# A change to a kernel

A Trainium2 kernel in raw Bass. Each change is traced through the code before it is run; then its result is given, and at the end why.

## The inputs

From the reference program:

~~~python
kernel_name = 'mk_sandwich_d1_jaxref_r4_64e541'
~~~

The reference program's inputs, by name, type and shape:

~~~text
L0_attn_x: float32 [2, 2048, 256]
L0_attn_Wq: float32 [256, 256]
L0_attn_Wk: float32 [256, 256]
L0_attn_Wv: float32 [256, 256]
L0_attn_Wo: float32 [256, 256]
L0_attn_q_norm_w: float32 [16]
L0_attn_k_norm_w: float32 [16]
L0_ffn_w1_w: float32 [1024, 256]
L0_ffn_w1_s: float32 [1024]
L0_ffn_w2_w: float32 [1024, 256]
L0_ffn_w2_s: float32 [1024]
L0_ffn_h1_w: float32 [1024, 1024]
L0_ffn_h1_s: float32 [1024]
L0_ffn_h2_w: float32 [1024, 1024]
L0_ffn_h2_s: float32 [1024]
L0_ffn_w3_w: float32 [256, 1024]
L0_ffn_w3_s: float32 [256]
~~~

## The kernel

This version passes the check below. Parts that the changes do not touch are left out, as marked.

~~~python
# ... lines 1 to 3 stand in the diff
from concourse import mybir
F32 = mybir.dt.float32
F32R = mybir.dt.float32r
I32 = mybir.dt.int32
ALU = mybir.AluOpType
ACT = mybir.ActivationFunctionType
AX = mybir.AxisListType
P = 128
B, T, D = 2, 2048, 256
H, HD = 16, 16
HID = 1024
NT = B * T // P
TPB = T // P
DC = D // P
HC = HID // P
QH = 4
NU = B * H // QH
QW = 512
NQT = T // QW
KPQ = QW // P
PARTS = 4 * HD
ROWS = PARTS + 1
PAIRS = QH // 2
STRIP = 32
LN_EPS = 1e-5
RMS_EPS = 1e-6
MASKED = -1e30
TG = 4
NG = NT // TG
MAX_SCORE = 40.0
W_CHUNK = 2048
# ... lines 35 to 44 stand in the diff
    def __init__(self, nc, start):
        self.nc, self.at = nc, start
    def __call__(self, name, shape, dt=F32):
        t = self.nc.alloc_sbuf_tensor_at(name, shape, dt, offset=self.at)
        self.at += -(-4 * int(np.prod(shape[1:])) // 32) * 32
        return t
def turn_of(u, i, buffers):
    return (u * NGR + i) % buffers
def at(it, per, n):
    return it * per + n
def wait(eng, sem, value):
    if not isinstance(value, int) or value > 0:
        eng.wait_ge(sem, value)
# ... lines 58 to 60 left out
class Chain:
    def __init__(self, eng, passed, sem, base=0):
        self.eng, self.passed, self.sem, self.base, self.n = eng, passed, sem, base, 0
    def add(self, ins):
        self.n += 1
        ins.then_inc(self.sem, 1)
    def join(self):
        wait_apart(self.eng, self.passed, self.sem, self.base + self.n)
# ... lines 69 to 73 left out
def peeled(eng, n, body):
    body(0, True, False)
    with eng.Fori(1, n - 1) as it:
        body(it, False, False)
    body(n - 1, False, True)
def score_banks():
    out = []
    for qt in reversed(range(NQT)):
        banks, k0 = [], KPQ * qt
        for h in range(QH):
            banks.append(([(k0, h, 0, 512, 0)], [0]))
        for h in range(QH):
            banks.append(([(k0 + 1, h, 128, 384, 0), (k0 + 3, h, 384, 128, 384)], [0, 384]))
        for h in range(2):
            banks.append(([(k0 + 2, h, 256, 256, 0), (k0 + 2, h + 2, 256, 256, 256)], [0, 256]))
        for kb in reversed(range(k0)):
            for h in range(QH):
# ... lines 91 to 122 stand in the diff
    qk_parts = dram("qk_parts", [2, 2, B, H * HD, T])
    v_all = dram("v_all", [NU, P, TPB, QH * STRIP])
    neg_max = dram("neg_max", [B * H, T])
    attn_t = dram("attn_t", [B, H * HD, T])
    with ExitStack() as top:
        g = Shared()
        g.ctx = top
        g.passed = top.enter_context(nc.semaphore("passed"))
        g.k_in = [top.enter_context(nc.semaphore(f"k_in{i}")) for i in range(NQT)]
        g.q_in = [top.enter_context(nc.semaphore(f"q_in{i}")) for i in range(NQT)]
        g.wo_in = top.enter_context(nc.semaphore("wo_in"))
        g.v_in = [top.enter_context(nc.semaphore(f"v_in{i}")) for i in range(NQT)]
        g.psum = top.enter_context(nc.psum_tensor("psum", [P, 8 * QW], F32))
        g.bank = [g.psum[:, i * QW:(i + 1) * QW] for i in range(8)]
        arena = Arena(nc, -(-nc.sbuf_base // 32) * 32)
        g.ident = arena("ident", [P, P])
# ... lines 139 to 150 left out
        work = Arena(nc, work_at)
        g.QT = work("QT", [P, PAIRS, T], F32R)
        g.KT = work("KT", [P, PAIRS, T], F32R)
        g.V = work("V", [P, TPB, QH, STRIP])
        o_at = work.at
        g.o_sb = [work(f"o_sb{i}", [P, QW]) for i in range(2)]
        g.den = work("den", [P, QW])
        g.o_norm = [work(f"o_norm{i}", [P, QW]) for i in range(2)]
# ... lines 159 to 165 stand in the diff
        g.gate = [dense(f"gate{i}", [P, QW]) for i in range(2)]
        g.at_in = dense("at_in", [P, DC, QW])
        assert dense.at == o_at
        g.y = dense("y", [P, TG, D])
        g.ob = dense("ob", [P, TG, D])
        g.S3 = dense("S3", [P, D])
        assert dense.at <= staged_at
        dense.at = staged_at
        g.x_in = dense("x_in", [P, TG, D])
        g.xf = dense("xf", [P, TG, D])
        assert dense.at == probs_at
        g.hb_s = dense("hb_s", [P, 2, HC, QW], F32R)
        g.xfT = dense("xfT", [P, DC, QW])
        assert dense.at == work.at
        g.Wo = dense("Wo", [P, DC, D])
        g.S = dense("S_scales", [P, 4, HC])
# ... lines 182 to 194 left out
        first = prep(nc, g, Arena(nc, weights_at), work_at, Arena(nc, probs_at), Arena(nc, work.at), x, wq, wk, wv, qw, kw, cos, sin,
                     qk_parts, v_all)
        heads = attention(nc, g, x, wo, wffn, w1s, w2s, h1s, h2s, qk_parts, v_all, attn_t, first)
        layers = ffn(nc, g, Arena(nc, weights_at), wffn, w3s, x, qk_parts, v_all, neg_max, attn_t, out, heads)
        with nc.Block() as block:
            @block.sync
            def _(sp):
# ... lines 202 to 206 left out
            def _(pool):
# ... lines 208 to 211 left out
            def _(act):
# ... lines 213 to 217 left out
            def _(pe):
# ... lines 219 to 222 left out
            def _(dve):
# ... lines 224 to 227 left out
def prep(nc, g, low, low_end, middle, high, x, wq, wk, wv, qw, kw, cos, sin, qk_parts, v_all):
    ident, passed, bank = g.ident, g.passed, g.bank
    ctx = g.ctx
    def sem(name):
        return ctx.enter_context(nc.semaphore(name + "_p"))
    hi = low("hi", [P, 2, 4, QW], F32R)
    lo = low("lo", [P, 2, 4, QW], F32R)
    X = middle("X", [P, NPIECE * TG, D])
# ... lines 236 to 249 left out
    S = high("S", [P, TPB, HD // 2])
# ... lines 251 to 263 left out
    p_tq = [bank[6 + i].rearrange("p (c t) -> p c t", t=P) for i in range(2)]
    x_in = [sem(f"x_in{i}") for i in range(NPIECE)]
# ... lines 266 to 279 left out
    xnT_ready = sem("xnT_ready")
# ... lines 281 to 291 left out
    lo_ready = sem("lo_ready")
# ... lines 293 to 297 left out
    def piece_of(it):
        return NQT - 1 - it % NQT
    def batch_of(it):
        return it // NQT
    xv = x.rearrange("(n j p) d -> n p j d", j=TG, p=P)
    def sync(sp):
        def load_x(it):
            sp.dma_start(X[:, it * TG:(it + 1) * TG, :], xv[batch_of(it) * NQT + piece_of(it)]).then_inc(x_in[it], 16)
# ... lines 306 to 314 stand in the diff
        def store_v(it):
            keys = slice(piece_of(it) * KPQ, (piece_of(it) + 1) * KPQ)
            units = slice(batch_of(it) * H // QH, (batch_of(it) + 1) * H // QH)
            sp.wait_ge(v_ready, at(it, TG, TG))
            sp.dma_start(v_all[units].rearrange("u p k e -> p u k e")[:, :, keys],
                         vst[it % 2][:]).then_inc(v_out[it % 2], 16)
        def store_parts(it):
            for part, (buf, ready) in enumerate(((hi, hi_ready), (lo, lo_ready))):
                sp.wait_ge(ready, at(it, TG, TG))
                for qk in range(2):
                    dst = qk_parts[part, qk, batch_of(it)].rearrange("(c p) t -> p c t", p=P)[
                        :, :, piece_of(it) * QW:(piece_of(it) + 1) * QW]
                    sp.dma_start(dst, buf[:, it % 2, 2 * qk:2 * qk + 2, :].bitcast(F32)).then_inc(parts_out[it % 2], 16)
        def load(it):
            sp.wait_ge(parts_out[it % 2], (it // 2 + 1) * 64)
            sp.wait_ge(v_out[it % 2], (it // 2 + 1) * 16)
            load_pair_piece(sp, qk_parts, g.QT, g.KT, 0, piece_of(it), g.q_in[piece_of(it)], g.k_in[piece_of(it)])
            load_v_piece(sp, v_all, g.V, 0, piece_of(it), g.v_in[piece_of(it)])
# ... lines 333 to 340 left out
    def gpsimd(pool):
        pool.memset(ident[:], 0.0).then_inc(ident_ready, 1)
# ... lines 343 to 346 left out
        pool.affine_select(out=ident[:], in_=ident[:], compare_op=ALU.not_equal, fill=1.0, base=0,
                           pattern=[[-1, P]], channel_multiplier=1).then_inc(ident_ready, 1)
        for buf in vst:
            pool.memset(buf[:], 1.0).then_inc(pads_ready, 1)
        for n in range(NTILE):
# ... lines 352 to 356 left out
            wait(pool, tq_ready, n - 1)
# ... lines 358 to 361 left out
    def put_hi(act, n):
        s, it, j = n % 2, n // TG, n % TG
        act.wait_ge(tq_ready, n + 1)
        wait(act, parts_out[it % 2], it // 2 * 64)
        nc.scalar.copy(hi[:, it % 2, :, j * P:(j + 1) * P], p_tq[s]).then_inc(hi_ready, 1)
# ... lines 367 to 418 left out
    def vector(dve):
        step = Chain(dve, passed, dve_step)
        def stats(n, i):
            nc.vector.bn_stats(g_stats[:, i, :], X[:, n * TG + i, :]).then_inc(stat_step, 1)
        def aggregate(n, i0=0, i1=TG):
            wait_apart(dve, passed, stat_step, 2 * n * TG + i0 + i1)
            for i in range(i0, i1):
                nc.vector.bn_aggr(g_mv[:, i, :], g_stats[:, i, :]).then_inc(stat_step, 1)
            wait_apart(dve, passed, stat_step, 2 * n * TG + 2 * i1)
            dve.nop().then_inc(var_ready, 1)
        def factors_of(n, i0, i1, count):
            dve.wait_ge(std_ready, count)
            nc.vector.reciprocal(norm[:, n, 0, i0:i1], g_std[:, i0:i1]).then_inc(rstd_ready, 1)
            wait_apart(dve, passed, rstd_ready, count)
# ... lines 433 to 435 left out
            wait_apart(dve, passed, norm_ready, count)
        def factors(n):
            factors_of(n, 0, TG, n + 2)
        def some_stats(n, i0, i1, landed):
            dve.wait_ge(landed, 16)
            for i in range(i0, i1):
                stats(n, i)
            aggregate(n, i0, i1)
# ... lines 444 to 466 left out
        def put_lo(n):
            s, it, j = n % 2, n // TG, n % TG
            dve.wait_ge(hi_ready, n + 1)
            wait(dve, parts_out[it % 2], it // 2 * 64)
            nc.vector.tensor_tensor(lo[:, it % 2, :, j * P:(j + 1) * P], p_tq[s],
                                    hi[:, it % 2, :, j * P:(j + 1) * P].bitcast(F32),
                                    ALU.subtract).then_inc(lo_ready, 1)
        for n in range(NTILE):
            s, it, j = n % 2, n // TG, n % TG
            if 0 < it < NPIECE - 2:
                if j == 0:
                    dve.wait_ge(x_in[it + 2], 16)
                if j < 2:
                    stats(it + 2, 2 * j)
                    stats(it + 2, 2 * j + 1)
                elif j == 2:
                    aggregate(it + 2)
                else:
# ... lines 485 to 492 stand in the diff
            dve.wait_ge(sq_ready, n + 1)
            wait(dve, rms_ready, n - 1)
            nc.vector.tensor_reduce(ms[:, s, :], sq[:, s, :].rearrange("p (g d) -> p g d", d=HD),
                                    AX.X, ALU.add).then_inc(ms_ready, 1)
            wait(dve, rc_ready, n - 1)
            rotate(nc, p_qk[s], ra[:, s, :], rb[:, s, :], T1[:, pos], T2[:, pos]).then_inc(rb_ready, 1)
            dve.wait_ge(rms_ready, n + 1)
            wait(dve, rd_ready, n - 1)
            nc.vector.reciprocal(ri[:, s, :], rms[:, s, :]).then_inc(ri_ready, 1)
            if n == 0:
                some_stats(1, 0, TG, x_in[1])
# ... lines 504 to 506 left out
        for n in (NTILE - 2, NTILE - 1):
# ... lines 508 to 510 left out
            nc.vector.tensor_copy(hi[:, it % 2, :, j * P:(j + 1) * P], p_tq[s]).then_inc(hi_ready, 1)
            put_lo(n)
    def turn_x(pe, n):
        s = n % 2
        pe.wait_ge(xn_ready, n + 1)
        wait(pe, xnT_ready, n - 1)
        for c in range(DC):
            ins = pe.transpose(p_tp[s][:, c, :], xn[:, s, c * P:(c + 1) * P], ident[:])
        ins.then_inc(xt_ready, 1)
    def turn_qk(pe, n):
        s = n % 2
        pe.wait_ge(rd_ready, n + 1)
        wait(pe, lo_ready, n - 1)
# ... lines 524 to 533 stand in the diff
            s = n % 2
            if 0 < n < NTILE - 1:
                turn_x(pe, n + 1)
            pe.wait_ge(xnT_ready, n + 1)
            wait(pe, rb_ready, n - 1)
            for c in range(DC):
                pe.matmul(p_qk[s], xnT[:, s, c, :], W[:, c, 0:2 * D], start=(c == 0), stop=(c == DC - 1))
            wait(pe, v_ready, n - 1)
            if n == 0:
                pe.wait_ge(w_in[1], 16)
            for c in range(DC):
# ... lines 545 to 550 stand in the diff
    parts = Shared()
    parts.sync, parts.gpsimd, parts.scalar, parts.vector, parts.tensor = sync, gpsimd, scalar, vector, tensor
    parts.turn_qk, parts.n = turn_qk, NTILE
    parts.v_ready, parts.xnT_ready, parts.rb_ready, parts.sq_ready, parts.lo_ready = (
        v_ready, xnT_ready, rb_ready, sq_ready, lo_ready)
    return parts
def rotate(nc, qk, ra, rb, t1, t2):
# ... lines 558 to 560 left out
    for a in range(2):
        ins = nc.vector.tensor_tensor(
            rb4[:, :, :, a * half:(a + 1) * half], qk4[:, :, :, (1 - a) * half:(2 - a) * half],
            t2[:, :, a * half:(a + 1) * half].unsqueeze(2).to_broadcast([P, 2, H, half]), ALU.mult)
    return ins
def load_v_piece(sp, v_all, V, u, piece, landed):
    keys = slice(piece * KPQ, (piece + 1) * KPQ)
    sp.dma_start(V[:, keys], v_all.rearrange("u p k (h e) -> u p k h e", e=STRIP)[u, :, keys]).then_inc(landed, 16)
def load_quad_piece(sp, qk_parts, QT, KT, u, piece, landed):
    b, quad = u // (H // QH), u % (H // QH)
    for side, rows in ((0, (0, 0, 1, 1)), (1, (0, 1, 0, 1))):
# ... lines 572 to 576 left out
def load_pair_piece(sp, qk_parts, QT, KT, u, piece, q_in, k_in):
    b, quad = u // (H // QH), u % (H // QH)
    for side, rows in ((1, (0, 1, 0, 1)), (0, (0, 0, 1, 1))):
        for half in range(2):
            for r, part in enumerate(rows):
# ... lines 582 to 585 left out
                sp.dma_start(dst, src).then_inc((q_in, k_in)[side], 16)
def load_shift(sp, neg_max, QT, u, piece, landed):
    src = neg_max.rearrange("(u o h) t -> u o h t", h=QH, o=1)[u, :, :, piece * QW:(piece + 1) * QW]
    sp.dma_start(QT[4 * HD:ROWS, :, piece * QW:(piece + 1) * QW].bitcast(F32), src).then_inc(landed, 16)
def unbounded_attention(nc, g, s_, qk_parts, v_all, neg_max, attn_t):
    ident, passed, ctx = g.ident, g.passed, g.ctx
    def sem(name):
        return ctx.enter_context(nc.semaphore(name + "_u"))
    QS = s_("QS", [P, QH, T], F32R)
    KS = s_("KS", [P, QH, T], F32R)
    V = s_("V_u", [P, TPB, QH, STRIP])
# ... lines 597 to 605 left out
    p_s = [g.psum[:, i * T:(i + 1) * T] for i in range(2)]
# ... lines 607 to 628 left out
    items = [(qt, kb, h, max(0, kb - KPQ * qt) * P) for qt in range(NQT)
             for kb in [*range(KPQ * qt, KPQ * (qt + 1)), *range(KPQ * qt)] for h in range(QH)]
    NI = len(items)
    cuts = [kb >= KPQ * qt for qt, kb, _, _ in items]
    NCUT = sum(cuts)
    ends = [max(n for n, item in enumerate(items) if item[0] == qt) for qt in range(NQT)]
# ... lines 635 to 689 left out
    def tensor(pe):
        with unbounded(pe):
            pe.wait_ge(consts_r, 2)
            pe.wait_ge(ones_ready, 1)
            with pe.Fori(0, NU) as u:
                pe.wait_ge(loaded, at(u, NLOAD, NLOAD))
                for n in range(NR):
                    h, qb = n // TPB, n % TPB
                    buf = p_s[n % 2]
# ... lines 699 to 712 left out
                for i, (qt, kb, h, q0) in enumerate(items):
# ... lines 714 to 721 left out
                    if kb == KPQ * qt and h == 0:
                        pe.wait_ge(raw_ready, at(u, NQT, qt + 1))
                    pe.matmul(p_out[h * STRIP:(h + 1) * STRIP, q0:QW], V[:, kb, h, :], prob[:, 0:w],
                              start=(kb == KPQ * qt), stop=(kb == (KPQ * qt - 1 if qt else 3)),
                              skip_group_check=True).then_inc(used, 1)
                pe.wait_ge(raw_ready, at(u, NQT, NQT + 1))
    def vector(dve):
        with unbounded(dve):
            dve.wait_ge(consts, 2)
            nc.vector.tensor_copy(future[:], future_f[:]).then_inc(consts_r, 1)
            nc.vector.tensor_copy(ident_r[:], ident[:]).then_inc(consts_r, 1)
            dve.nop().then_inc(mx_ready, 2)
            dve.nop().then_inc(raw_ready, 1)
            dve.nop().then_inc(fin_ready, 1)
            with dve.Fori(0, NU) as u:
# ... lines 737 to 742 left out
                nc.vector.tensor_scalar(neg[:], p_s[0][0:NR, 0:P], -1.0, None, ALU.mult).then_inc(neg_ready, 1)
                dve.wait_ge(neg_out, at(u, 16, 16))
                for qt in range(NQT):
                    dve.wait_ge(used, at(u, NI, ends[qt] + 1))
                    wait_apart(dve, passed, fin_ready, at(u, NQT, qt + 1))
                    nc.vector.tensor_copy(o_raw[:], p_out).then_inc(raw_ready, 1)
                    wait_apart(dve, passed, raw_ready, at(u, NQT, qt + 2))
                    nc.vector.stream_shuffle(o_den[:], o_raw[:], [HD] * STRIP).then_inc(den_ready, 1)
                    wait_apart(dve, passed, den_ready, at(u, NQT, qt + 1))
                    nc.vector.reciprocal(o_den[:], o_den[:]).then_inc(rden_ready, 1)
                    wait_apart(dve, passed, rden_ready, at(u, NQT, qt + 1))
                    dve.wait_ge(fin_out, at(u, NQT * QH * 16, (qt + 1) * QH * 16))
                    nc.vector.tensor_tensor(o_fin[:], o_raw[:], o_den[:], ALU.mult).then_inc(fin_ready, 1)
    parts = Shared()
    parts.sync, parts.gpsimd, parts.scalar, parts.tensor, parts.vector = sync, gpsimd, scalar, tensor, vector
    return parts
def attention(nc, g, x, wo, wffn, w1s, w2s, h1s, h2s, qk_parts, v_all, attn_t, prepared):
    QT, KT, V, q_in, k_in, v_in, passed, bank = g.QT, g.KT, g.V, g.q_in, g.k_in, g.v_in, g.passed, g.bank
    ctx = g.ctx
# ... lines 762 to 768 stand in the diff
    scores_ready = sem("scores_ready")
    probs_ready = sem("probs_ready")
    masked = sem("masked")
    probs_used = sem("probs_used")
    o_copied = sem("o_copied")
    den_ready = sem("den_ready")
    rden_ready = sem("rden_ready")
    o_ready = sem("o_ready")
    o_out = [sem(f"o_out{i}") for i in range(2)]
    NDMA = 8 * 16
    p_flag = p_o[1][0:1, 0:1]
    END = NU - 1
    s_in = sem("s_in")
    at_in = sem("at_in_0")
    x_in = sem("x_in_0")
# ... lines 784 to 797 left out
    def project_tile(pe, j):
# ... lines 799 to 804 left out
        for c in range(DC):
            ins = pe.matmul(y_0(j), g.at_0[:, c, j * P:(j + 1) * P], g.Wo[:, c, :], start=(c == 0), stop=(c == DC - 1))
        ins.then_inc(y_made, 1)
    def turn_pair(pe, b):
        pe.wait_ge(xf_ready, 2 * b + 2)
        if b == 0:
            pe.wait_ge(o_copied, at(END, NQT, 3))
        else:
            pe.wait_ge(xs_ready, 2)
        for j in (0, 1):
            for c in range(DC):
                col = (j * DC + c) * P
                ins = pe.transpose(p_o[0][:, col:col + P], g.xf[:, 2 * b + j, c * P:(c + 1) * P], g.ident[:])
        ins.then_inc(xt_ready, 1)
    def early(pe, i):
        if i == FLAG_AT:
            pe.wait_ge(o_copied, at(END, NQT, 2))
# ... lines 822 to 832 left out
    def mix_pair(dve, step, b):
        pair = slice(2 * b, 2 * b + 2)
# ... lines 835 to 858 left out
    def put_rstd(pool, k):
        b, n = k // 2, k % 2
        pair = slice(2 * b, 2 * b + 2)
# ... lines 862 to 864 left out
    def store_outputs(sp, u, i, load):
        piece = NQT - 1 - i
# ... lines 867 to 870 left out
        for h in range(QH):
            sp.dma_start(attn_t[b].rearrange("(q h d) t -> q h d t", h=QH, d=HD)[
                quad, h, :, piece * QW:(piece + 1) * QW],
                o_norm[i % 2][h * STRIP:h * STRIP + HD, :]).then_inc(o_out[i % 2], 16)
    def load_chunk(sp, chunk):
        sp.dma_start(staged[:], wffn[chunk]).then_inc(w_in, 16)
    def sync(sp):
        for s in range(2):
            sp.nop().then_inc(o_out[s], 64)
# ... lines 880 to 882 left out
        def load_qk(u, piece):
            wait_apart(sp, passed, scores_ready, at(u, NGR, LAST[piece] + 1))
# ... lines 885 to 887 left out
        def body(u, chunks, last):
            for i, piece in enumerate(reversed(range(NQT))):
                if not last:
                    load_qk(u, piece)
                store_o(u, i, not last)
                if i == 0 and chunks > 0:
                    load_weights(2 * u + 1)
                if i == NQT - 1 and chunks > 1:
                    load_weights(2 * u + 2)
        with sp.Fori(0, W_CHUNKS // 2) as u:
            body(u, 2, False)
        body(W_CHUNKS // 2, 0, False)
        assert W_CHUNKS // 2 == END - 2
        for s in range(2):
            sp.wait_ge(o_out[s], (NU // B * NQT // 2 + 1) * 64)
# ... lines 903 to 905 left out
        load_x(sp, g, x, 0, x_in)
        for i, w in enumerate((w1s, w2s, h1s, h2s)):
            sp.dma_start(g.S[:, i, :], w).then_inc(s_in, 16)
        body(END - 1, 0, False)
        for i in range(NQT - 1):
            store_o(END, i, False)
    def sync_end(sp):
        store_outputs(sp, END, NQT - 1, False)
# ... lines 914 to 1037 stand in the diff
            nc.vector.stream_shuffle(den[:], o_sb[i % 2][:], [HD] * STRIP).then_inc(den_ready, 1)
        def invert(u, i):
            dve.wait_ge(den_ready, at(u, NQT, i + 1))
            nc.vector.reciprocal(den[:], den[:]).then_inc(rden_ready, 1)
        def norm_o(u, i):
            dve.wait_ge(rden_ready, at(u, NQT, i + 1))
# ... lines 1044 to 1058 left out
        def body(u, chunks):
            for i in range(NQT):
                copy_o(u, i)
                spread_den(u, i)
                invert(u, i)
                norm_o(u, i)
                if i < chunks:
                    for quarter in range(4):
                        round_weights(2 * u + i, quarter)
# ... lines 1068 to 1072 left out
        nc.vector.tensor_reduce(g.worst[:], g.w_diff[:], AX.X, ALU.max).then_inc(worst_ready, 1)
        body(END - 1, 0)
        put_flag(dve)
        step = Chain(dve, passed, step_m)
# ... lines 1077 to 1097 left out
    parts.o_copied, parts.probs_used = o_copied, probs_used
# ... lines 1099 to 1105 left out
def project(pe, g, banks, y_made):
    for j in range(TG):
        for c in range(DC):
            ins = pe.matmul(banks[j // 2][:, (j % 2) * D:(j % 2 + 1) * D], g.at_in[:, c, j * P:(j + 1) * P],
                            g.Wo[:, c, :], start=(c == 0), stop=(c == DC - 1))
        ins.then_inc(y_made, 1)
def turn_xf(pe, g, banks, xt_ready):
    for j in range(TG):
        for c in range(DC):
            col = ((j % 2) * DC + c) * P
            ins = pe.transpose(banks[j // 2][:, col:col + P], g.xf[:, j, c * P:(c + 1) * P], g.ident[:])
# ... lines 1117 to 1135 left out
def ln_stats(nc, g, step, n, tile, var_ready, j0=0, j1=TG):
# ... lines 1137 to 1144 left out
def ln_apply(nc, g, step, n, tile, out, j0=0, j1=TG):
# ... lines 1146 to 1151 left out
def mix_again(nc, g, x, attn_t, banks, tag):
    passed = g.passed
    def sem(name):
        return g.ctx.enter_context(nc.semaphore(name + tag))
    at_in = sem("at_in")
    x_in = sem("x_in")
    split = sem("split")
    y_made = sem("y_made")
    step_m = sem("step")
# ... lines 1161 to 1180 left out
        step = Chain(dve, passed, step_m)
# ... lines 1182 to 1205 left out
def ffn(nc, g, low, wffn, w3s, x, qk_parts, v_all, neg_max, attn_t, out, heads):
    passed, S, S3, xfT, xs, x2 = g.passed, g.S, g.S3, g.xfT, g.xs, g.x2
    gate, y, ob, temp, ha, hb, ha_s, hb_s = g.gate, g.y, g.ob, g.temp, g.ha, g.hb, g.ha_s, g.hb_s
    N_TEMP = len(temp)
    if True:
        def sem(name):
            return g.ctx.enter_context(nc.semaphore(name + "_ffn"))
        NBK = 6
# ... lines 1214 to 1216 left out
        bank = g.bank[:NBK]
# ... lines 1218 to 1222 left out
        x_in = sem("x_in_f")
# ... lines 1224 to 1248 left out
        def weights(Wx):
            flat = Wx[:].rearrange("p q e -> p (q e)")
            cut, mats = 0, []
            for rows, cols in ((D, HID), (D, HID), (HID, D), (HID, HID), (HID, HID)):
                size = rows // P * cols
# ... lines 1254 to 1256 left out
        def meet(eng):
            eng.nop().then_inc(met, 1)
            eng.wait_ge(met, 5)
        def by_inputs(eng, program, *general):
            eng.wait_ge(heads.fine_ready, 1)
# ... lines 1262 to 1269 left out
        if True:
            def sync(sp):
                sp.nop().then_inc(out_done, 16)
                def store(turn):
                    sp.dma_start(ov[turn], ob[:]).then_inc(out_done, 16)
                def body(it, first, last):
                    if not last:
                        wait_apart(sp, passed, y_made, at(it, TG, TG))
                        load_at(sp, g, attn_t, (it + 2) % NG, at_in)
                    if not first:
                        wait_apart(sp, passed, ob_ready, it)
                        store(it - 1)
                    if not last:
                        wait_apart(sp, passed, step_m, at(it, MIX_STEPS, MIX_X2))
                        load_x(sp, g, x, (it + 2) % NG, x_in)
                        wait_apart(sp, passed, blocks_ready, it + 1)
                        place_blocks(sp, y[:].rearrange("p j d -> p (j d)"), xfT[:], xt_in)
                def end_heads(sp):
                    heads.sync_end(sp)
                    sp.dma_start(S3[:], w3s.partition_broadcast(P)).then_inc(s3_in, 16)
                def program(exact):
                    if not exact:
                        for i in range(W_CHUNKS):
# ... lines 1293 to 1299 stand in the diff
                    if exact:
                        end_heads(sp)
                    peeled(sp, NG, body)
                    for b in range(2):
                        pair = slice(2 * b, 2 * b + 2)
                        sp.wait_ge(ob_ready, NG + b)
                        sp.dma_start(ov[NG - 1, :, pair], ob[:, pair]).then_inc(out_done, 16)
# ... lines 1307 to 1309 left out
                    sp.wait_ge(x_in, NG * 16)
# ... lines 1311 to 1313 left out
            def tensor(pe):
# ... lines 1315 to 1324 left out
                def program(exact):
                    W1, W2, W3, H1, H2 = weights(g.Wr if exact else g.Wf)
                    order = [(p, c) for p in range(2) for c in range(HC - 1)] + [(0, HC - 1), (1, HC - 1)]
# ... lines 1328 to 1330 left out
                    def body(it, first, last):
                        n = 0
                        def use(width, steps, *more):
                            nonlocal n
                            products = (steps,) + more
                            cuts = [range(len(steps) - 2), range(len(steps) - 2, len(steps))] if more else [range(len(steps))]
                            for ks in cuts:
                                for u, product in enumerate(products):
                                    if ks.start == 0:
                                        wait_read(it, n + u - NBK)
                                    for k in ks:
# ... lines 1342 to 1344 left out
                                        ins = pe.matmul(bank[(n + u) % NBK][:, 0:width], w, m, start=(k == 0),
                                                        stop=(k == len(product) - 1))
                                    if ks.stop == len(product):
                                        ins.then_inc(pe_ready, 1)
                            n += len(products)
                        pe.wait_ge(xs_ready, at(it, 2 * DC, 2 * DC))
                        for m in range(HC):
                            for W in (W1, W2):
                                col = slice(m * P, (m + 1) * P)
# ... lines 1354 to 1362 left out
                        for layer, (W, src_s, src) in enumerate(((H1, ha_s, ha), (H2, hb_s, hb))):
# ... lines 1364 to 1366 left out
                            for m in range(HC):
                                col = slice(m * P, (m + 1) * P)
# ... lines 1369 to 1394 left out
                    def body(it, first, last):
                        for m in range(HC):
                            n = 2 * m
                            act.wait_ge(pe_ready, at(it, USES, n + 1))
                            act.wait_ge(h1_ready, at(it, HC, m + 1))
                            nc.scalar.activation(gate[m % 2][:], bank[n % NBK][:], ACT.Silu,
                                                 scale=S[:, 0, m:m + 1]).then_inc(gate_ready, 1)
                        if not first:
                            tail(it - 1)
                        if not last:
                            for k in range(2):
                                act.wait_ge(var_m, at(it, 2, k + 1))
                                nc.scalar.activation(g.sd[:, k], g.mv[:, k, :, 1], ACT.Sqrt).then_inc(std_m, 1)
                        for layer, whole_out in ((2, hb), (3, ha)):
                            for m in range(HC):
                                n = layer * HC + m
                                k = (layer - 1) * HC + m
                                act.wait_ge(pe_ready, at(it, USES, n + 1))
                                if exact:
                                    act.wait_ge(parts_ready, at(it, NPARTS, 2 * k + 2))
                                dst = temp[k % N_TEMP][:] if exact else whole_out[:, m, :]
                                nc.scalar.activation(dst, bank[n % NBK][:], ACT.Gelu,
                                                     scale=S[:, layer, m:m + 1]).then_inc(h23_ready, 1)
# ... lines 1418 to 1572 left out
~~~

## The check

Each version is built for the chip and then run in the instruction-level simulator with its race detector on. The run must end, and the outputs must be finite and agree with the reference within bounds. A version can fail by a data race, a semaphore race, a deadlock, NaN or inf, wrong values, a read of memory that it has not written, or a refusal by the build. The simulator fills memory that was never written with NaN and refuses most reads of bytes that still belong to an earlier tile. The race detector takes semaphore waits and drains, with what follows from them, as order. Queue order serves between TensorE's matmuls and transposes, except in the row-tile case below; on another engine it does not order a compute instruction's write after an earlier compute instruction's read, whatever the distance. It also counts as data races, when nothing orders them, two engines on one PSUM bank and 32-partition quadrant, reads included; two matmuls from different row tiles of one tiling mode into one bank and quadrant; and two Pool instructions in which different Q7 cores both read or both write the same 16 partitions, the cores being counted from each operand's start partition. A wait on an engine's compute instruction covers its earlier compute instructions. Most reads of SBUF or PSUM bytes last written under another tensor's name are refused, padding included.

## Change 1, to the kernel above

~~~diff
--- before.py
+++ after.py
@@ -1,3 +1,4 @@
+import itertools
 from contextlib import ExitStack
 import numpy as np
 import concourse.bass as bass
@@ -35,10 +36,10 @@
 W_CHUNKS = (2 * D * HID + 2 * HID * HID + HID * D) // P // W_CHUNK
 WSTEPS = 12
 NPIECE = B * NQT
-FLAG_AT = 6
-PROJECT_AT = (12, 14, 22, 24)
-TURN_AT = (38, 48)
-WARM = 24
+FLAG_AT = 5
+PROJECT_AT = (9, 11, 15, 16)
+TURN_AT = (25, 30)
+WARM = 26
 class Shared:
     pass
 class Arena:
@@ -91,32 +92,69 @@
                 banks.append(([(kb, h, 0, 512, 0)], []))
         out.append((qt, banks))
     return out
+def score_pairs():
+    out = []
+    for qt, banks in score_banks():
+        banks = [[item + (item[0] >= KPQ * qt,) for item in items] for items, _ in banks]
+        out += [(qt, banks[i:i + 2]) for i in range(0, len(banks), 2)]
+    return out
+def half_of(items, second):
+    out = []
+    for kb, h, q0, w, c, tri in items:
+        c0, c1 = max(c, second * QW // 2), min(c + w, (second + 1) * QW // 2)
+        if c0 < c1:
+            out.append((kb, h, q0 + c0 - c, c1 - c0, c0 - second * QW // 2, tri and c0 == c))
+    return out
+PAIRS_OF_BANKS = score_pairs()
+NTRIPLE = 22
 def score_groups():
+    def placed(p, items, col):
+        return [(p, (kb, h, q0, w, col + c, tri)) for kb, h, q0, w, c, tri in items]
     groups = []
-    for qt, banks in score_banks():
-        assert len(banks) % 2 == 0
-        for i in range(0, len(banks), 2):
-            groups.append((qt, banks[i:i + 2], i == len(banks) - 2))
+    for t in range(NTRIPLE):
+        _, (low, high) = PAIRS_OF_BANKS[3 * t + 1]
+        for second, p in enumerate((3 * t, 3 * t + 2)):
+            _, (first, last) = PAIRS_OF_BANKS[p]
+            groups.append((3, [placed(p, first, 0) + placed(3 * t + 1, half_of(low, second), 3 * QW // 2),
+                               placed(3 * t + 1, half_of(high, second), QW) + placed(p, last, 2 * QW)]))
+    for p in range(3 * NTRIPLE, len(PAIRS_OF_BANKS)):
+        _, (first, last) = PAIRS_OF_BANKS[p]
+        groups.append((2, [placed(p, first, 0), placed(p, last, QW)]))
     return groups
-def in_turn(banks):
-    out = []
-    for k in range(2):
-        for n, (items, _) in enumerate(banks):
-            out += [(n, item) for item in items[k:k + 1]]
+def in_step(queues):
+    queues, work, out = [list(q) for q in queues], [0] * len(queues), []
+    while any(queues):
+        n = min((work[n], n) for n in range(len(queues)) if queues[n])[1]
+        work[n] += queues[n][0][1][3]
+        out.append(queues[n].pop(0))
     return out
-GROUPS = score_groups()
+def value_units():
+    units = []
+    for qt in reversed(range(NQT)):
+        mine = [p for p, pair in enumerate(PAIRS_OF_BANKS) if pair[0] == qt]
+        cuts = [mine[0:2], mine[2:4], mine[4:5]] + [mine[p:p + 2] for p in range(5, len(mine), 2)]
+        units += [(qt, cut, n == 0, n == len(cuts) - 1) for n, cut in enumerate(cuts)]
+    return units
+GROUPS = [(size, in_step(rows)) for size, rows in score_groups()]
+UNITS = value_units()
 NGR = len(GROUPS)
-NPB = 9
-NSB = 3
-LAG = 4
-assert NGR % 2 == 0
-HAS_TRI = [any(tri for _, tri in banks) for _, banks, _ in GROUPS]
+NUN = len(UNITS)
+NPB = 6
+NSB = 2
+LAG = 2
+assert NGR % 2 == 0 and NPB % 2 == 0
+PIECES = [[(i, (n, item)) for i, (_, products) in enumerate(GROUPS) for n, item in products if n in cut]
+          for _, cut, _, _ in UNITS]
+UNIT_GROUP = [max(i for i, _ in pieces) for pieces in PIECES]
+GROUP_UNIT = [max(k for k, pieces in enumerate(PIECES) if any(i == n for n, _ in pieces)) for i in range(NGR)]
+HAS_TRI = [any(item[5] for _, item in products) for _, products in GROUPS]
 NMASK = sum(HAS_TRI)
-FIRST = {}
-for _i, (_qt, _banks, _) in enumerate(GROUPS):
-    for _items, _ in _banks:
-        FIRST.setdefault(_items[0][0] // KPQ, _i)
-LAST = {qt: i for i, (qt, _, ends) in enumerate(GROUPS) if ends}
+IN_GROUP = [({PAIRS_OF_BANKS[p][0] for p, _ in products}, {item[0] // KPQ for _, item in products})
+            for _, products in GROUPS]
+FIRST = {piece: min(i for i in range(NGR) if piece in IN_GROUP[i][1]) for piece in range(NQT)}
+QFIRST = {qt: min(i for i in range(NGR) if qt in IN_GROUP[i][0]) for qt in range(NQT)}
+LAST = {qt: max(i for i in range(NGR) if qt in IN_GROUP[i][0]) for qt in range(NQT)}
+LAST_UNIT = {qt: max(k for k, unit in enumerate(UNITS) if unit[0] == qt) for qt in range(NQT)}
 def build(nc, x, wq, wk, wv, wo, qw, kw, cos, sin, wffn, w1s, w2s, h1s, h2s, w3s, out):
     def dram(name, shape):
         return nc.dram_tensor(name, shape, F32, kind="Internal").ap()
@@ -159,7 +197,7 @@
         staged_at = work.at
         g.staged = work("staged", [P, W_CHUNK])
         probs_at = work.at
-        g.probs = [work(f"probs{i}", [P, 2 * QW]) for i in range(NPB)]
+        g.probs = [work(f"probs{i}", [P, 3 * QW]) for i in range(NPB)]
         dense = Arena(nc, work_at)
         ha_at = dense.at
         g.ha_s = dense("ha_s", [P, 2, HC, QW], F32R)
@@ -306,9 +344,9 @@
         def load_w(j, w):
             sp.dma_start(W[:, :, j * D:(j + 1) * D], w.rearrange("(c p) n -> p c n", p=P)).then_inc(w_in[j // 2], 16)
         sp.dma_start(X[:, 0:1], xv[piece_of(0), :, 0:1]).then_inc(x_first, 16)
-        sp.dma_start(X[:, 1:TG], xv[piece_of(0), :, 1:TG]).then_inc(x_in[0], 16)
         load_w(0, wq)
         load_w(1, wk)
+        sp.dma_start(X[:, 1:TG], xv[piece_of(0), :, 1:TG]).then_inc(x_in[0], 16)
         load_w(2, wv)
         for it in range(1, NPIECE):
             load_x(it)
@@ -485,8 +523,13 @@
                     factors(it + 2)
             if n == 1:
                 factors(1)
+                dve.wait_ge(x_in[2], 16)
+                stats(2, 0)
+                stats(2, 1)
             if n == 2:
-                some_stats(2, 0, TG, x_in[2])
+                stats(2, 2)
+                stats(2, 3)
+                aggregate(2)
             if n == 3:
                 factors(2)
             pos = piece_of(it) * TG + j
@@ -524,10 +567,12 @@
         for c in range(4):
             ins = pe.transpose(p_tq[s][:, c, :], rd[:, s, c * P:(c + 1) * P], ident[:])
         ins.then_inc(tq_ready, 1)
+    def warm_up(pe, times):
+        for _ in range(times):
+            pe.transpose(p_tq[1][:, 0, :], ident[:], ident[:])
     def tensor(pe):
         pe.wait_ge(ident_ready, 2)
-        for _ in range(WARM):
-            pe.transpose(p_tq[1][:, 0, :], ident[:], ident[:])
+        warm_up(pe, WARM)
         turn_x(pe, 0)
         pe.wait_ge(w_in[0], 32)
         for n in range(NTILE):
@@ -545,6 +590,7 @@
                 ins = pe.matmul(p_v[s], xnT[:, s, c, :], W[:, c, 2 * D:3 * D], start=(c == 0), stop=(c == DC - 1))
             ins.then_inc(qkv_ready, 1)
             if n == 0:
+                warm_up(pe, 8)
                 turn_x(pe, 1)
             if n >= 2:
                 turn_qk(pe, n - 2)
@@ -762,7 +808,7 @@
     def sem(name):
         return ctx.enter_context(nc.semaphore(name))
     o_sb, den, o_norm, staged, probs = g.o_sb, g.den, g.o_norm, g.staged, g.probs
-    p_s = [g.psum[:, 2 * QW * i:2 * QW * (i + 1)] for i in range(NSB)]
+    p_s = [g.psum[:, 3 * QW * i:3 * QW * (i + 1)] for i in range(NSB)]
     p_o = [bank[6], bank[7]]
     w_in = sem("w_staged")
     w_step = sem("w_step")
@@ -914,124 +960,124 @@
         for s in range(2):
             sp.wait_ge(o_out[s], (NU * NQT // 2 + 1) * 64)
     def gpsimd(pool):
-        def mask(buf, kinds):
-            b0 = 0
-            while b0 < len(kinds):
-                tri, m = kinds[b0], b0 + 1
-                if len(tri) == 1:
-                    while m < len(kinds) and kinds[m] == tri:
-                        m += 1
-                    v = buf[:, b0 * QW:m * QW].rearrange("p (n c) -> p n c", c=QW)[:, :, 0:P]
-                elif tri:
-                    v = buf[:, b0 * QW:m * QW].rearrange("p (a c) -> p a c", c=P)[
-                        :, 0:tri[1] // P + 1:tri[1] // P, :]
-                if tri:
-                    ins = nc.gpsimd.affine_select(out=v, in_=v, compare_op=ALU.is_ge, fill=0.0, base=0,
-                                                  pattern=[[0, v.shape[1]], [1, P]],
-                                                  channel_multiplier=-1)
-                b0 = m
+        def mask(buf, windows):
+            windows = sorted(windows)
+            while windows:
+                run = windows[:1]
+                for w in windows[1:]:
+                    even = list(itertools.takewhile(windows.__contains__, itertools.count(windows[0], w - windows[0])))
+                    run = max(run, even, key=len)
+                step = run[1] - run[0] if len(run) > 1 else P
+                v = buf.rearrange("p (n c) -> p n c", c=P)[:, run[0] // P:run[-1] // P + 1:step // P, :]
+                ins = nc.gpsimd.affine_select(out=v, in_=v, compare_op=ALU.is_ge, fill=0.0, base=0,
+                                              pattern=[[0, v.shape[1]], [1, P]], channel_multiplier=-1)
+                windows = [w for w in windows if w not in run]
             return ins
         def put_mask(u, i):
             wait_apart(pool, passed, probs_ready, at(u, NGR, i + 1 + NSB))
-            mask(probs[turn_of(u, i, NPB)], [tuple(tri) for _, tri in GROUPS[i][1]]).then_inc(masked, 1)
+            mask(probs[turn_of(u, i, NPB)], [item[4] for _, item in GROUPS[i][1] if item[5]]).then_inc(masked, 1)
         MASKS = [i for i in range(NGR) if HAS_TRI[i]]
         pool.memset(g.ones[:], 1.0).then_inc(ones_ready, 1)
         for u in range(END):
             for i in MASKS:
                 put_mask(u, i)
         for i in MASKS:
-            if i > LAST[NQT - 1] and i == min(k for k in MASKS if k > LAST[NQT - 1]):
+            if i == QFIRST[NQT - 2]:
                 for k in range(4):
                     put_rstd(pool, k)
             put_mask(END, i)
     def scalar(act):
         nc.scalar.activation(g.warm[:], g.ident[:, 0:1], ACT.Exp)
         act.nop().then_inc(probs_ready, NSB)
+        def units_of(n):
+            return n // NGR * NUN + GROUP_UNIT[n % NGR] + 1 if n >= 0 else 0
         def body(u):
-            for i, (qt, banks, ends) in enumerate(GROUPS):
-                n = len(banks) * QW
+            for i, (size, _) in enumerate(GROUPS):
+                n = size * QW
                 act.wait_ge(scores_ready, at(u, NGR, i + 1))
-                act.wait_ge(probs_used, at(u, NGR, i + 1))
+                wait(act, probs_used, units_of(u * NGR + i - NPB))
                 nc.scalar.activation(probs[turn_of(u, i, NPB)][:, 0:n], p_s[turn_of(u, i, NSB)][:, 0:n],
                                      ACT.Exp).then_inc(probs_ready, 1)
         for u in range(NU):
             body(u)
     def tensor(pe):
-        pe.nop().then_inc(probs_used, NPB)
         def scores(u, i):
-            qt, banks, _ = GROUPS[i]
             for piece in range(NQT):
                 if i == FIRST[piece]:
                     pe.wait_ge(k_in[piece], at(u, NDMA, NDMA))
-            if i == 0 or GROUPS[i - 1][0] != qt:
-                pe.wait_ge(q_in[qt], at(u, NDMA, NDMA))
+            for qt in range(NQT):
+                if i == QFIRST[qt]:
+                    pe.wait_ge(q_in[qt], at(u, NDMA, NDMA))
             pe.wait_ge(probs_ready, at(u, NGR, i + 1))
-            for n, (kb, h, q0, w, c) in in_turn(banks):
+            for p, (kb, h, q0, w, c, _) in GROUPS[i][1]:
+                qt = PAIRS_OF_BANKS[p][0]
                 rows = slice((h % 2) * PARTS, (h % 2 + 1) * PARTS)
-                ins = pe.matmul(p_s[turn_of(u, i, NSB)][:, n * QW + c:n * QW + c + w],
+                ins = pe.matmul(p_s[turn_of(u, i, NSB)][:, c:c + w],
                                 KT[rows, h // 2, kb * P:(kb + 1) * P],
                                 QT[rows, h // 2, qt * QW + q0:qt * QW + q0 + w],
                                 start=True, stop=True)
             ins.then_inc(scores_ready, 1)
-        def values(u, i, last=False):
-            qt, banks, ends = GROUPS[i]
+        def values(u, unit):
+            qt, cut, begins, _ = UNITS[unit]
             order = NQT - 1 - qt
-            if i == 0 or GROUPS[i - 1][0] != qt:
+            i = UNIT_GROUP[unit]
+            if begins:
                 pe.wait_ge(o_copied, at(u, NQT, order + 1))
-                if last and order == 1:
+                if u == 0 and unit == 0:
+                    pe.wait_ge(prepared.lo_ready, prepared.n)
+                if u == END and order == 1:
                     pe.wait_ge(y_used, 2)
-                if last and order == 2:
+                if u == END and order == 2:
                     pe.wait_ge(xs_ready, 4)
             if qt == NQT - 1:
-                piece = min(kb for items, _ in banks for kb, *_ in items) // KPQ
+                piece = min(item[0] for _, (_, item) in PIECES[unit]) // KPQ
                 pe.wait_ge(v_in[piece], at(u, 16, 16))
             pe.wait_ge(probs_ready, at(u, NGR, i + 1 + NSB))
-            if HAS_TRI[i]:
-                pe.wait_ge(masked, at(u, NMASK, sum(HAS_TRI[:i + 1])))
-            for n, (items, _) in enumerate(banks):
-                for kb, h, q0, w, c in items:
-                    ins = pe.matmul(p_o[order % 2][h * STRIP:(h + 1) * STRIP, q0:q0 + w],
-                                    V[:, kb, h, :], probs[turn_of(u, i, NPB)][:, n * QW + c:n * QW + c + w],
-                                    start=(kb == KPQ * qt), stop=(kb == (0 if qt else 3)),
-                                    skip_group_check=True)
+            cuts = [group for group, (_, item) in PIECES[unit] if item[5]]
+            if cuts:
+                pe.wait_ge(masked, at(u, NMASK, sum(HAS_TRI[:max(cuts) + 1])))
+            for group, (kb, h, q0, w, c, _) in by_heads(unit):
+                ins = pe.matmul(p_o[order % 2][h * STRIP:(h + 1) * STRIP, q0:q0 + w],
+                                V[:, kb, h, :], probs[turn_of(u, group, NPB)][:, c:c + w],
+                                start=(kb == KPQ * qt), stop=(kb == (0 if qt else 3)),
+                                skip_group_check=True)
             ins.then_inc(probs_used, 1)
-        def body(u, first, last):
-            for i in range(0, NGR, 2):
-                for k in range(i, i + 2):
-                    if k + NSB < NGR:
-                        scores(u, k + NSB)
-                    elif not last:
-                        scores(u + 1, k + NSB - NGR)
-                if first and i == 0:
+        def by_heads(unit):
+            heads_ = [[(group, item) for group, (_, item) in PIECES[unit] if item[1] == h] for h in range(QH)]
+            return in_step(heads_)
+        def body(u):
+            for i in range(NGR):
+                if i + NSB < NGR:
+                    scores(u, i + NSB)
+                elif u < END:
+                    scores(u + 1, i + NSB - NGR)
+                if u == 0 and i == 0:
                     prepared.turn_qk(pe, prepared.n - 1)
-                if first and i == LAG:
-                    pe.wait_ge(prepared.lo_ready, prepared.n)
-                if last:
+                if u == END:
                     early(pe, i)
-                for k in range(i, i + 2):
-                    if k >= LAG:
-                        values(u, k - LAG, last)
-                    elif not first:
-                        values(u - 1, NGR + k - LAG)
+                for v, unit in due(u * NGR + i):
+                    values(v, unit)
+        def due(step):
+            return [(u, k) for u in range(NU) for k, i in enumerate(UNIT_GROUP) if u * NGR + i + LAG == step]
         pe.wait_ge(prepared.v_ready, prepared.n)
+        pe.wait_ge(prepared.xnT_ready, prepared.n)
         scores(0, 0)
-        pe.wait_ge(prepared.xnT_ready, prepared.n)
-        scores(0, 1)
         prepared.turn_qk(pe, prepared.n - 2)
         pe.wait_ge(prepared.rb_ready, prepared.n)
         pe.wait_ge(prepared.sq_ready, prepared.n)
-        scores(0, 2)
-        assert NSB == 3
+        scores(0, 1)
+        assert NSB == 2
         for u in range(NU):
-            body(u, u == 0, u == NU - 1)
-        for i in range(LAG):
-            values(NU - 1, NGR - LAG + i, True)
+            body(u)
+        for step in range(NU * NGR, NU * NGR + LAG):
+            for u, unit in due(step):
+                values(u, unit)
         pe.wait_ge(probs_ready, NU * NGR + NSB)
     def vector(dve):
         dve.nop().then_inc(o_copied, 2)
         dve.nop().then_inc(w_step, WSTEPS)
         def copy_o(u, i):
-            dve.wait_ge(probs_used, at(u, NGR, LAST[NQT - 1 - i] + 1 + NPB))
+            dve.wait_ge(probs_used, at(u, NUN, LAST_UNIT[NQT - 1 - i] + 1))
             nc.vector.tensor_copy(o_sb[i % 2][:], p_o[i % 2]).then_inc(o_copied, 1)
         def spread_den(u, i):
             wait_apart(dve, passed, o_copied, at(u, NQT, i + 1 + 2))
@@ -1293,7 +1339,7 @@
                             sp.dma_start(g.Wf[:, i, :], wffn[i]).then_inc(w_in, 16)
                         sp.wait_ge(w_in, W_CHUNKS * 16)
                     else:
-                        sp.wait_ge(heads.probs_used, NU * NGR + NPB)
+                        sp.wait_ge(heads.probs_used, NU * NUN)
                         sp.wait_ge(heads.xf_ready, TG)
                     load_at(sp, g, attn_t, 1, at_in)
                     load_x(sp, g, x, 1, x_in)
~~~

### Trace

1. Hunks in order.
 - `import itertools`.
 - `FLAG_AT`, `PROJECT_AT`, `TURN_AT` and `WARM` are renumbered.
 - Score groups become three-bank groups, with the middle bank split by `half_of`. Values are regrouped as `UNITS`. NPB 9→6, NSB 3→2, LAG 4→2.
 - `probs` is `[P, 3*QW]`.
 - Prep: the `X[:, 1:TG]` load moves after wq and wk. The statistics of piece 2 are spread over n=1 and n=2. Eight more warm-up transposes go into `p_tq[1]`.
 - `p_s` becomes two slots of three banks.
 - Pool `mask`, ScalarE waits, and PE `scores`/`values`/`body` are rewritten. `copy_o` and the sync program count units.

2. Counts. Banks per qt are 10+16*qt: 58, 42, 26, 10, so the pairs are 29, 21, 13, 5, together 68. With `NTRIPLE = 22`, 66 pairs give 44 groups and 2 pairs remain, so NGR = 46, which is even. Probs space is 9\*2\*512\*4 = 36864 bytes before and 6\*3\*512\*4 = 36864 after, so the arena asserts are not moved. Nothing here.

3. PSUM handover from prep. `p_s[0]` is banks 0-2, `p_s[1]` banks 3-5, `p_o` 6 and 7. The old order waited `v_ready` for banks 0-1, `xnT_ready` for 2-3, and `rb_ready`/`sq_ready` for 4-5. The new `scores(0, 0)` waits `v_ready` and `xnT_ready`; `scores(0, 1)` also waits `rb_ready` and `sq_ready`. Each three-bank slot therefore has all the waits it needs. Unit 0 writes `p_o[0]` after `prepared.lo_ready`. Closed.

4. Prep additions. `warm_up(pe, 8)` writes bank 7 at n=0, while the first `turn_qk` into `p_tq[1]` is for tile 1 at n=3. Nothing reads the bank between, and only full-height PE instructions write it. `stats(2, 0)` and `stats(2, 1)` follow `dve.wait_ge(x_in[2], 16)`. At n=2 stats 2 and 3 precede `aggregate(2)`, whose count 2\*2\*4+4 = 20 is the same as before: pieces 0 and 1 add 16, four stats add 4. Closed.

5. Masks. Is a triangle lost when an item is split? `(k0+1,h,128,384,0)` gives halves (c 0, w 256, tri) and (c 0, w 128, not tri). `(k0+3,...,384)` gives c 128, tri, in the second half. `(k0+2,...,256)` gives c 0, tri. Every 128-column triangle stays whole, and all windows are multiples of 128. `mask` takes even runs of them with the same affine pattern. Values are right.

6. Probability slots. Exp of group i waits `units_of(i - 6)`. Pair 3t lies in group 2t, 3t+1 in both 2t and 2t+1, 3t+2 in 2t+1. A unit holds at most two pairs, so the last unit reading group i-6 has `UNIT_GROUP` at most i-5 and is issued at step i-3. `scores(u, i+2)` at step i needs exp i (count i+3 with 2 from the nop), which needs scores i, issued earlier, and of the units only that earlier one. No cycle. The next wrap for i=0 of u=1 waits units of group 40 of u=0 by the same arithmetic. The final count is `NU * NUN`, one increment per unit.

7. Early work of the last unit. The flag at step 5 comes after the previous attention unit's last values at steps 0-1. Projection ends at step 16. qt=3 ends with pair 28, group 19, values at step 21, before the turn at 25. qt=2 begins with pairs 29-30, near step 22, after the projection. qt=1 begins at pair 50, group 34 or so, step 36, after the turn at 30. The bodies of `early` are partly left out, but the order of steps fits. `QFIRST[2]` is group 19, which holds pair 29 and is in MASKS.

8. Row tiles in `scores`. `rows = slice((h % 2) * PARTS, (h % 2 + 1) * PARTS)` with PARTS 64: even h runs on partitions 0-63, odd h on 64-127, two row tiles of one 64-row mode. Before the change, each bank held one h, or h with h+2, so a single parity per bank. Which parities meet in a bank now? For t=0, pair 0 is banks h=0 and h=1; pair 1 is low h=2 and high h=3; pair 2 is h=0 and h=1 of kb 13.
 - Row queue 0: first, h 0, columns 0-511 (bank 0); half of low, h 2, at `3 * QW // 2` = 768-1023 (bank 1).
 - Row queue 1: half of high, h 3, at 512-767 (bank 1); last, h 1, at 1024-1535 (bank 2).
 
 Bank 1 receives an even-h and an odd-h matmul.

9. Does `in_step` or a wait order the two? Work starts [0, 0]: h 0 (512) is issued, then high half h 3 (256) at work [512, 0], then h 1 at [512, 256], then low half h 2 at [512, 640 or 768]. The issue order is bank 0 upper tile, bank 1 lower tile, bank 2 lower tile, bank 1 upper tile. There is no `wait_ge` in the loop over `GROUPS[i][1]`; only `ins.then_inc(scores_ready, 1)` ends it. The first wait for `probs_ready` stands before the whole group. All outputs cover 128 partitions, hence all four quadrants.

10. Could queue order close it? The check gives TensorE queue order except between matmuls from different row tiles of one tiling mode into one bank and quadrant. The Trainium skill's PSUM page says two TensorE writes from different row tiles of one tiling mode into one bank and quadrant collide, and leaves the synchronization to software. The spacing by one matmul makes overlap less likely in time, but is not a semaphore order. A middle group, such as t=10 (pairs 30-32), has the same parities, since low is always even h and high always odd. It recurs in all 44 triple groups. The last two groups hold whole banks and are clean.

11. `values` uses 128-key contraction over all rows, with heads in separate 32-partition quadrants, so it adds no row-tile conflict. Accumulation per head keeps its order through `in_step` over heads.

12. Weighing: numbers, slot reuse, handover and deadlock all close. What remains is the shared middle bank of the three-bank groups, written from both row tiles without a wait, from the first `scores(0, 0)` on. The forecast is a data race of the PSUM bank kind; the only doubt is whether the detector grants order through the intervening same-tile matmul.

Verdict before the run: it fails with a data race (chance of passing: 23 in 100).

### Result

The version failed with a data race.

~~~text
PsumBankConflict: PSUM bank conflict (core 0): PE WRITE(psum) and the earlier PE WRITE(psum) both use PSUM bank 1, partitions 0-31, and nothing orders them: the earlier instruction is PE instruction #348 and engine PE is only synchronized with PE instructions through #346. PSUM collision: two Tensor Engine matmuls from different row tiles (stationary operands at SBUF partitions 64 and 0, tiling mode 64x128) write the same PSUM bank quadrant (partitions 0-127 and 0-127) without ordering. The PE array runs different row tiles of one tiling mode concurrently; on trn2 this is NRT error 1004 (PSUM_COLLISION) at 4 or more fp32 columns per matmul and silently wrong sums at 1-2 columns.
Prior Instruction I-6041 :  PE Matmult out=[dt.float32@psum_set+512:[[4096, 128], [1, 256]]] in=[dt.float32r@QT_60_set+265728:[[4096, 64], [1, 256]], dt.float32r@KT_61_set+265728:[[4096, 64], [1, 128]]] start_tensor_calc=True stop_tensor_calc=True tile_size=(64, 128) tile_position=(64, 0) 
Current Instruction I-6043 :  PE Matmult out=[dt.float32@psum_set+768:[[4096, 128], [1, 256]]] in=[dt.float32r@QT_60_set+3584:[[4096, 64], [1, 256]], dt.float32r@KT_61_set+3584:[[4096, 64], [1, 128]]] start_tensor_calc=True stop_tensor_calc=True tile_size=(64, 128) tile_position=(0, 0)  update:S[scores_ready]++1
~~~

## Trying a fix

Step 8 found it. Current #I-6043 is low h 2 at psum+768, row tile 0; earlier I-6041 is high h 3 at psum+512, tile 64: both bank 1. Each middle bank needs one head parity, so whole low goes to group 2t and whole high to group 2t+1.

~~~diff
--- before.py
+++ after.py
@@ -99,11 +99,4 @@
         out += [(qt, banks[i:i + 2]) for i in range(0, len(banks), 2)]
     return out
-def half_of(items, second):
-    out = []
-    for kb, h, q0, w, c, tri in items:
-        c0, c1 = max(c, second * QW // 2), min(c + w, (second + 1) * QW // 2)
-        if c0 < c1:
-            out.append((kb, h, q0 + c0 - c, c1 - c0, c0 - second * QW // 2, tri and c0 == c))
-    return out
 PAIRS_OF_BANKS = score_pairs()
 NTRIPLE = 22
@@ -114,8 +107,8 @@
     for t in range(NTRIPLE):
         _, (low, high) = PAIRS_OF_BANKS[3 * t + 1]
-        for second, p in enumerate((3 * t, 3 * t + 2)):
+        even, odd = placed(3 * t + 1, low, QW), placed(3 * t + 1, high, QW)
+        for p, upper, lower in ((3 * t, even, []), (3 * t + 2, [], odd)):
             _, (first, last) = PAIRS_OF_BANKS[p]
-            groups.append((3, [placed(p, first, 0) + placed(3 * t + 1, half_of(low, second), 3 * QW // 2),
-                               placed(3 * t + 1, half_of(high, second), QW) + placed(p, last, 2 * QW)]))
+            groups.append((3, [placed(p, first, 0) + upper, lower + placed(p, last, 2 * QW)]))
     for p in range(3 * NTRIPLE, len(PAIRS_OF_BANKS)):
         _, (first, last) = PAIRS_OF_BANKS[p]
~~~

Every bank now has one row tile, and slot reuse follows the exponential. Pairs stay in the same groups, so unit counts and waits hold; all 1536 columns are still written. Whole banks also remove a hidden fault: a split first key block would issue start=True twice per head in one p_o bank and quadrant, clearing the first half's bits. The row tiles get 1024 and 512 columns. Early work and left-out lines remain the risk. Chance of passing: 84 in 100.

The patched version passed the check.

The run confirms that one head parity per middle bank lets the version pass; the patched version was not run on a chip. The patch cures the fault and adds no wait. It gives up the column split: the row tiles get 1024 and 512 columns in each three-bank group, where they had 768 each. A completion wait inside `scores`, between the two parities, was another place. That the split start alone gives wrong values was not tested.

## Why change 1 failed

The deciding rule is on the Trainium skill's PSUM page and in the message: queue order does not serve between two matmuls from different row tiles of one tiling mode that write one PSUM bank and quadrant. In the kernel before the change each score bank held one parity: one head, or h with h+2.

A chip can be harmed wherever the two matmuls overlap in time, and no wait keeps them apart: the page reports error 1004 at 4 or more fp32 columns, and here each matmul into the shared bank writes at least 128.

Likely the failing version also gave wrong values (not run). It splits pairs 1 and 64, whose blocks carry `start=(kb == KPQ * qt)`. By the same page a starting matmul clears the written-bits of its whole bank in the quadrants it writes. The second half's start so clears the first half's bits for that head, and the next matmul onto each of those columns overwrites it instead of adding to it.

The trace in hindsight. The forecast of the trace was right, and by the true cause: steps 8 to 10 hold, and the run confirms the pair.

Of step 9's "[512, 640 or 768]", the first group, which the step follows, has [512, 768]; [512, 640] occurs in the second group.

Step 5's "Values are right" is likely false (not run). Pair 1, heads 2 and 3 at kb 12, is split into two starting matmuls per head. Step 11's kept order does not help, and step 12's "numbers ... all close" falls with it. The patched version lacks this fault, since it splits no bank.

The result settles step 12's doubt: an intervening matmul gives no order. Step 7 rested partly on the left-out bodies of `early`.

To carry over. When matmul outputs are repacked into shared PSUM banks, list for each bank and 32-partition quadrant the row tiles of its writers of one tiling mode, and keep it to one row tile or put a completion wait or an explicit drain between different ones. Where a starting matmul is split by columns, check that its second start does not clear the first half's written-bits.
